# A change to a kernel

A Trainium2 kernel in Tile for eight cores. Each change is traced through the code before it is run; then its result is given, and at the end why.

## The inputs

From the reference program:

~~~python
kernel_name = 'mk_adj_preln_d2_adj_r2_426c06'
_drawn_inputs = setup_float32
def setup_float32(seed: int=0):
    np.random.seed(seed)
    _w = jnp.asarray
    def _rec_inputs():
        import jax
        import jax.numpy as jnp
        _gk = jax.random.key(0)
        x = -0.000929 + 1 * jax.random.normal(jax.random.fold_in(_gk, 1), (8192, 64), jnp.float32)
        _a = jax.random.bernoulli(jax.random.fold_in(_gk, 2), 0.000244141, (8192, 8192))
        _a = jnp.logical_or(_a, jnp.eye(8192, dtype=bool))
        _af = _a.astype(jnp.float32)
        _af = _af * jax.random.uniform(jax.random.fold_in(_gk, 3), (8192, 8192), jnp.float32, 0.05, 1)
        adj = _af
        return (x, adj)
    x, adj = _rec_inputs()
    def _L0_gnn_setup():
        import jax, jax.numpy as jnp
        import numpy as np
        HOP = 2
        N = 8192
        HIDDEN = 64
        key = jax.random.key(0)
        k1, k2, k3 = jax.random.split(key, 3)
        user_embs = jax.random.normal(k1, (N, HIDDEN), dtype=jnp.float32)
        adj = jax.random.uniform(k2, (N, N), dtype=jnp.float32)
        limit = float(np.sqrt(6.0 / (2 * HIDDEN + HIDDEN)))
        W = jax.random.uniform(k3, (HOP, 2 * HIDDEN, HIDDEN), dtype=jnp.float32, minval=-limit, maxval=limit)
        return {'user_embs': user_embs, 'adj': adj, 'W': W}
    _L0_gnn_all = _L0_gnn_setup()
    _L0_gnn_in = {k: v for k, v in _L0_gnn_all.items() if k in ('W',)}
    del _L0_gnn_all
    def _L1_gnn_setup():
        import jax, jax.numpy as jnp
        import numpy as np
        N = 8192
        NFEAT = 64
        NHID = 64
        key = jax.random.key(0)
        k1, k2, k3, k4 = jax.random.split(key, 4)
        x = jax.random.normal(k1, (N, NFEAT), dtype=jnp.float32)
        adj_matrix = jax.random.uniform(k2, (N, N), dtype=jnp.float32)
        degree_norm = jax.random.uniform(k3, (N, 1), dtype=jnp.float32)
        W = jax.random.normal(k4, (NFEAT, NHID), dtype=jnp.float32) / np.sqrt(NFEAT)
        b = jnp.zeros((NHID,), dtype=jnp.float32)
        return {'x': x, 'adj_matrix': adj_matrix, 'degree_norm': degree_norm, 'W': W, 'b': b}
    _L1_gnn_all = _L1_gnn_setup()
    _L1_gnn_in = {k: v for k, v in _L1_gnn_all.items() if k in ('W', 'b')}
    del _L1_gnn_all
    return {'x': x, 'adj': adj, 'L0_gnn_W': _L0_gnn_in['W'], 'L1_gnn_W': _L1_gnn_in['W'], 'L1_gnn_b': _L1_gnn_in['b']}
def setup_float32(seed=0):
    import zlib
    import numpy as np
    out = dict(_drawn_inputs(seed))
    spreads = {'L1_gnn_b': (0.0, 0.1)}
    factors = {}
    for name, (base, spread) in spreads.items():
        noise = np.random.default_rng([zlib.crc32(name.encode()), seed]).standard_normal(out[name].shape)
        drawn = base * np.exp(spread * noise) if base else spread * noise
        out[name] = jnp.asarray(drawn.astype(out[name].dtype))
    for name, factor in factors.items():
        out[name] = (out[name] * factor).astype(out[name].dtype)
    return out
def setup_inputs():
    return {k: jnp.asarray(v).astype(jnp.bfloat16) for k, v in setup_float32(0).items()}
~~~

## The kernel

This version passes the check below.

~~~python
import concourse.bass as bass
import concourse.tile as tile
from concourse import mybir
from concourse.masks import make_identity
BF = mybir.dt.bfloat16
FP = mybir.dt.float32
ALU = mybir.AluOpType
ACT = mybir.ActivationFunctionType
ENG = mybir.EngineType
GROUPS = [list(range(8))]
EPS = 1e-5
def input_shard_spec():
    return {}
def kernel(tc, ins, outs):
    nc = tc.nc
    x, adj, W0, W1, bias = (ins[k] for k in ("x", "adj", "L0_gnn_W", "L1_gnn_W", "L1_gnn_b"))
    out = outs[0]
    pid_sp = nc.sync.partition_id()
    adj_v = adj[:, :].rearrange("(q i s) (b f) -> s b i q f", i=32, s=64, b=4)
    x_v = x[:, :].rearrange("(p s) f -> p s f", s=64)
    out_v = out[:, :].rearrange("(p r s) f -> p r s f", r=8, s=8)
    with (
        tc.sbuf_pool(name="const", bufs=1) as const,
        tc.sbuf_pool(name="big", bufs=1) as big,
        tc.sbuf_pool(name="stage", bufs=3) as stage,
        tc.sbuf_pool(name="work", bufs=2) as work,
        tc.psum_pool(name="hop", bufs=4) as hop,
        tc.psum_pool(name="misc", bufs=2) as misc,
    ):
        Y1 = const.tile([128, 8, 512], BF, name="Y1")
        Y2 = [const.tile([128, 8, 128], BF, name="Y2_%d" % i) for i in range(3)]
        Y2 += [const.tile([128, 8, 64], BF, name="Y2_%d" % i) for i in (3, 4)]
        H3 = [const.tile([128, 8, 128], BF, name="H3_%d" % i) for i in range(4)]
        dests = [Y1] + Y2 + H3
        xo = const.tile([128, 8, 64], BF, name="xo")
        nc.sync.dma_start(out=xo[:], in_=x_v[:, bass.ds(pid_sp * 8, 8), :])
        wl = const.tile([128, 5, 64], BF, name="wl")
        for hh in range(2):
            sl = slice(64 * hh, 64 * hh + 64)
            nc.gpsimd.dma_start(out=wl[sl, 0:4, :], in_=W0[:, :, :].rearrange("k (u f) m -> f (k u) m", f=64))
            nc.gpsimd.dma_start(out=wl[sl, 4, :], in_=W1[:, :])
        brow = const.tile([1, 2, 64], BF, name="brow")
        for hh in range(2):
            nc.gpsimd.dma_start(out=brow[:, hh, :], in_=bias[None, :])
        ident = const.tile([128, 128], BF, name="ident")
        make_identity(nc, ident[:])
        mhalf = const.tile([128, 8], FP, name="mhalf")
        nc.gpsimd.memset(mhalf[:], -0.5)
        ones = const.tile([128, 128], BF, name="ones")
        nc.gpsimd.memset(ones[:], 1.0)
        sel = const.tile([128, 128], FP, name="sel")
        nc.gpsimd.memset(sel[:], 0.0)
        nc.gpsimd.memset(sel[0:64, 0:64], 1.0 / 32)
        nc.gpsimd.memset(sel[64:128, 64:128], 1.0 / 32)
        BD = const.tile([128, 6, 128], BF, name="BD")
        nc.gpsimd.memset(BD[:], 0.0)
        for hh in range(2):
            sl = slice(64 * hh, 64 * hh + 64)
            nc.scalar.copy(BD[sl, 0:5, sl], wl[sl, :, :])
            nc.scalar.mul(BD[sl, 5, sl], wl[sl, 4, :], -1.0)
        W0T, W0B, W1T, W1B, WL, WNEG = (BD[:, k, :] for k in range(6))
        AT = big.tile([128, 32, 8, 256], BF, name="AT")
        AT32 = AT[:].bitcast(FP)
        with (
            tc.collective(replica_groups=GROUPS, shared_outs=[d[:] for d in dests], sems=len(dests) + 4) as cc,
            tc.manual_schedule(engines={ENG.PE, ENG.DVE}),
        ):
            sem_of = {id(d): s for d, s in zip(dests, cc.sems)}
            def exchange(dst, src, sem=None):
                if sem is None:
                    sem, dst = sem_of[id(dst)], dst[:]
                inc = cc.remote_dma_broadcast_einops(dst, src, remote_sem=sem, repeat="R p f -> S p R f")
                cc.wait_inc(sem, inc, acquire=[dst])
            def load_pair(s, u):
                st = stage.tile([128, 2, 2048], BF, tag="st", name="st")
                for b in range(4):
                    nc.sync.dma_start(
                        out=st[32 * b:32 * b + 32, :, :],
                        in_=adj_v[bass.ds(pid_sp * 8 + s, 1), b, :, 2 * u:2 * u + 2, :].rearrange("o i q f -> (o i) q f"),
                    )
                return st
            def transpose_q(st, s, u, v):
                g = (s % 2) * 4 + s // 2
                q = 2 * u + v
                nc.vector.transpose(
                    out=AT32[:, :, g, 32 * q:32 * q + 32],
                    in_=st[:, v, :].bitcast(FP).rearrange("p (j J) -> p J j", J=32),
                )
            deg = hop.tile([128, 512], FP, tag="deg", name="deg", bufs=1)
            def mask(t, k):
                mk = work.tile([128, 4, 2, 256], BF, tag="mk", name="mk")
                nc.vector.tensor_scalar(mk[:], AT[:, 4 * k:4 * k + 4, t::4, :], 0.0, None, ALU.not_equal)
                return mk
            deg_state = {"first": True}
            def deg_mm(mk, t, k):
                for jj in range(4):
                    for half in range(2):
                        for par in range(2):
                            c = 2 * half + par
                            nc.tensor.matmul(
                                deg[32 * c:32 * c + 32, 128 * t:128 * t + 128], ones[:, 0:32],
                                mk[:, jj, half, par::2],
                                start=(t == 0 and k == 0 and jj == 0), stop=(t == 3 and k == 7 and jj == 3),
                                skip_group_check=True,
                            )
            def hop_mm(pt, lhsT, J, par, t, halves=(0, 1), cols=(0, 128), start=False, stop=False):
                for half in halves:
                    nc.tensor.matmul(
                        pt[64 * half:64 * half + 64, cols[0]:cols[1]], lhsT,
                        AT[:, J, half * 4 + t, 2 * cols[0] + par:2 * cols[1]:2],
                        start=start, stop=stop, skip_group_check=True,
                    )
            def hop1(pt, t, halves=(0, 1), cols=(0, 128), stop=True):
                for s in range(64):
                    R, sp = s // 8, s % 8
                    hop_mm(pt, Y1[:, R, 64 * sp:64 * sp + 64], s // 2, s % 2, t, halves, cols, stop=(stop and s == 63))
            def hop23(pt, Y, slots, t, start=False, stop=False):
                n = len(slots)
                for R in range(8):
                    for z, sp in enumerate(slots):
                        s = 8 * R + sp
                        first = R == 0 and z == 0
                        last = R == 7 and z == n - 1
                        hop_mm(pt, Y[:, R, 64 * z:64 * z + 64], s // 2, s % 2, t, start=start and first, stop=stop and last)
            def layernorm_relu(src, n, hout):
                st6 = work.tile([128, n, 6], FP, tag="ln6_%d" % n, name="ln6")
                mv = work.tile([128, n, 2], FP, tag="lnmv_%d" % n, name="lnmv")
                for i in range(n):
                    nc.vector.bn_stats(st6[:, i, :], src[:, i, :])
                for i in range(n):
                    nc.vector.bn_aggr(mv[:, i, :], st6[:, i, :])
                ve = work.tile([128, n], FP, tag="lnve_%d" % n, name="lnve")
                nc.vector.tensor_scalar(ve[:], mv[:, :, 1], EPS, None, ALU.add)
                rs = work.tile([128, n], FP, tag="lnrs_%d" % n, name="lnrs")
                nc.gpsimd.tensor_tensor(rs[:], ve[:], mhalf[:, 0:n], ALU.pow)
                cen = work.tile([128, n, 64], FP, tag="lnc_%d" % n, name="lnc", bufs=2 if n == 2 else 1)
                for i in range(n):
                    nc.vector.tensor_scalar(cen[:, i, :], src[:, i, :], mv[:, i, 0:1], 0.0, ALU.subtract, ALU.max)
                for i in range(n):
                    nc.vector.tensor_scalar(hout[:, i, :], cen[:, i, :], rs[:, i:i + 1], None, ALU.mult)
            h0 = const.tile([128, 8, 64], BF, name="h0")
            layernorm_relu(xo, 8, h0)
            h0T = const.tile([128, 4, 128], BF, name="h0T")
            ps = misc.tile([128, 512], BF, tag="m", name="ps_t")
            for t in range(4):
                nc.tensor.transpose(ps[:, t * 128:(t + 1) * 128], h0[:, 2 * t:2 * t + 2, :], ident[:])
            nc.scalar.copy(h0T[:].rearrange("p a b -> p (a b)"), ps[:])
            ps = misc.tile([128, 512], FP, tag="m", name="ps_y")
            for t in range(4):
                nc.tensor.matmul(ps[:, t * 128:(t + 1) * 128], h0T[:, t, :], W0T, start=True, stop=True)
            y1 = const.tile([128, 512], BF, name="y1")
            nc.scalar.copy(y1[:], ps[:])
            exchange(Y1, y1[:])
            x1T = const.tile([128, 4, 128], BF, name="x1T")
            y2 = const.tile([128, 4, 128], BF, name="y2")
            pt2 = [hop.tile([128, 128], FP, tag="hop", name="hop2") for _ in range(4)]
            def residual1(t):
                pt = hop.tile([128, 128], FP, tag="hop1", name="hop1", bufs=1)
                nc.tensor.matmul(pt[:], W0B, h0T[:, t, :], start=True, stop=False, skip_group_check=True)
                return pt
            def finish1(pt, t, halves, dst):
                if halves == (0, 1):
                    nc.scalar.activation(x1T[:, t, :], pt[:], ACT.Tanh)
                    ps = misc.tile([128, 128], FP, tag="m", name="ps_y2")
                    nc.tensor.matmul(ps[:], x1T[:, t, :], W1T, start=True, stop=True)
                    nc.scalar.copy(y2[:, t, :], ps[:])
                    exchange(dst, y2[:, t, :])
                else:
                    h = halves[0]
                    sl = slice(64 * h, 64 * h + 64)
                    nc.scalar.activation(x1T[sl, t, :], pt[sl, :], ACT.Tanh)
                    ps = misc.tile([128, 64], FP, tag="m", name="ps_y2")
                    nc.tensor.matmul(ps[:], x1T[sl, t, :], BD[sl, 2, sl], start=True, stop=True)
                    nc.scalar.copy(y2[:, t, sl], ps[:])
                    exchange(dst, y2[:, t, sl])
            def hop2(tp, t, stop=False):
                slots = ((0, 1), (2, 3), (4, 5), (6,), (7,))[tp]
                hop23(pt2[t], Y2[tp], slots, t, start=(tp == 0), stop=stop)
            def load_group(t, mask_t=None):
                k = 0
                for s in (2 * t, 2 * t + 1):
                    for u in range(2):
                        st = load_pair(s, u)
                        for v in range(2):
                            transpose_q(st, s, u, v)
                            if mask_t is not None:
                                deg_mm(mask(mask_t, k), mask_t, k)
                                k += 1
            load_group(0)
            pt = residual1(0)
            hop1(pt, 0)
            finish1(pt, 0, (0, 1), Y2[0])
            load_group(1, 0)
            hop2(0, 0)
            pt = residual1(1)
            hop1(pt, 1)
            finish1(pt, 1, (0, 1), Y2[1])
            load_group(2, 1)
            hop2(0, 1)
            hop2(1, 0)
            hop2(1, 1)
            pt = residual1(2)
            hop1(pt, 2)
            finish1(pt, 2, (0, 1), Y2[2])
            for u in range(2):
                st = load_pair(6, u)
                for v in range(2):
                    transpose_q(st, 6, u, v)
            hop2(0, 2)
            hop2(1, 2)
            for t in range(3):
                hop2(2, t)
            pt = residual1(3)
            hop1(pt, 3, (0,))
            finish1(pt, 3, (0,), Y2[3])
            st = load_pair(7, 0)
            for v in range(2):
                transpose_q(st, 7, 0, v)
            hop1(pt, 3, (1,), (0, 64), stop=False)
            st = load_pair(7, 1)
            for v in range(2):
                transpose_q(st, 7, 1, v)
            for t in range(3):
                hop2(3, t)
            hop1(pt, 3, (1,), (64, 128))
            finish1(pt, 3, (1,), Y2[4])
            mks = []
            for t in range(3):
                hop2(t, 3)
            hop2(3, 3)
            for k in range(8):
                deg_mm(mask(2, k), 2, k)
            for t in range(4):
                nc.tensor.matmul(pt2[t][:], W1B, x1T[:, t, :], start=False, stop=False, skip_group_check=True)
            xn = const.tile([128, 8, 64], FP, name="xn")
            h3 = const.tile([128, 8, 64], BF, name="h3")
            for t in range(4):
                hop2(4, t, stop=True)
                x2T = work.tile([128, 128], BF, tag="x2T", name="x2T")
                nc.scalar.activation(x2T[:], pt2[t][:], ACT.Tanh)
                ps = misc.tile([128, 128], BF, tag="m", name="ps_x2")
                nc.tensor.transpose(ps[:], x2T[:], ident[:])
                sl = slice(2 * t, 2 * t + 2)
                nc.vector.tensor_tensor(xn[:, sl, :], ps[:].rearrange("p (a b) -> p a b", a=2), xo[:, sl, :], ALU.add)
                layernorm_relu(xn[:, sl, :], 2, h3[:, sl, :])
                exchange(H3[t], h3[:, sl, :].rearrange("p a b -> p (a b)"))
            pt3 = [hop.tile([128, 128], FP, tag="hop", name="hop3") for _ in range(4)]
            def hop3(tp, t, stop=False):
                hop23(pt3[t], H3[tp], (2 * tp, 2 * tp + 1), t, start=(tp == 0), stop=stop)
            for t in range(4):
                hop3(0, t)
            h3T = const.tile([128, 4, 128], BF, name="h3T")
            ps = misc.tile([128, 512], BF, tag="m", name="ps_t3")
            for t in range(4):
                nc.tensor.transpose(ps[:, t * 128:(t + 1) * 128], h3[:, 2 * t:2 * t + 2, :], ident[:])
            nc.scalar.copy(h3T[:].rearrange("p a b -> p (a b)"), ps[:])
            for t in range(4):
                hop3(1, t)
            for k in range(8):
                deg_mm(mask(3, k), 3, k)
            dpart = const.tile([128, 512], FP, name="dpart")
            nc.scalar.copy(dpart[:], deg[:])
            hop3(2, 0)
            hop3(2, 1)
            ps = misc.tile([128, 512], FP, tag="m", name="ps_d")
            nc.tensor.matmul(ps[:], sel[:], dpart[:], start=True, stop=True)
            dsc = const.tile([128, 512], FP, name="dsc")
            nc.vector.tensor_scalar(dsc[:], ps[:], 1.0, None, ALU.max)
            nc.vector.reciprocal(dsc[:], dsc[:])
            nc.scalar.sqrt(dsc[:], dsc[:])
            hop3(2, 2)
            hop3(2, 3)
            og = const.tile([128, 4, 128], BF, name="og")
            for t in range(4):
                hop3(3, t, stop=True)
                nb = work.tile([128, 128], BF, tag="nb", name="nb")
                nc.vector.tensor_tensor(nb[:], pt3[t][:], dsc[:, t * 128:(t + 1) * 128], ALU.mult)
                ps = misc.tile([128, 128], FP, tag="m", name="ps_o")
                nc.tensor.matmul(ps[:], ones[0:1, :], brow[:].rearrange("o a b -> o (a b)"), start=True, stop=False)
                nc.tensor.matmul(ps[:], h3T[:, t, :], WL, start=False, stop=False)
                nc.tensor.matmul(ps[:], nb[:], WNEG, start=False, stop=True)
                nc.vector.scalar_tensor_tensor(
                    og[:, t, :], ps[:], 0.0, xn[:, 2 * t:2 * t + 2, :].rearrange("p a b -> p (a b)"), ALU.max, ALU.add)
                G = Y1[:, :, 128 * t:128 * t + 128]
                exchange(G, og[:, t, :], cc.sems[len(dests) + t])
                nc.sync.dma_start(
                    out=out_v[:, :, 2 * t:2 * t + 2, :].rearrange("p r s f -> p r (s f)"), in_=G)
~~~

## The check

Each version is built for the chip and then run in the instruction-level simulator with its race detector on. The run must end, and the outputs must be finite and agree with the reference within bounds. A version can fail by a data race, a semaphore race, a deadlock, NaN or inf, wrong values, a read of memory that it has not written, or a refusal by the build. The simulator fills memory that was never written with NaN and refuses most reads of bytes that still belong to an earlier tile. Tile gives a tile its slot at its first write; tiles of one tag take their slots in the order in which the code first writes them, while other ready work may be reordered; a deadlock over slots is found when the kernel is built.

## Change 1, to the kernel above

~~~diff
--- before.py
+++ after.py
@@ -22,16 +22,18 @@
     with (
         tc.sbuf_pool(name="const", bufs=1) as const,
         tc.sbuf_pool(name="big", bufs=1) as big,
-        tc.sbuf_pool(name="stage", bufs=3) as stage,
         tc.sbuf_pool(name="work", bufs=2) as work,
         tc.psum_pool(name="hop", bufs=4) as hop,
         tc.psum_pool(name="misc", bufs=2) as misc,
     ):
         Y1 = const.tile([128, 8, 512], BF, name="Y1")
-        Y2 = [const.tile([128, 8, 128], BF, name="Y2_%d" % i) for i in range(3)]
-        Y2 += [const.tile([128, 8, 64], BF, name="Y2_%d" % i) for i in (3, 4)]
-        H3 = [const.tile([128, 8, 128], BF, name="H3_%d" % i) for i in range(4)]
-        dests = [Y1] + Y2 + H3
+        Y2 = [const.tile([128, 8, 64], BF, name="Y2_%d" % i) for i in range(8)]
+        stages = [const.tile([128, 2, 2048], BF, name="st_%d" % i) for i in range(3)]
+        nst = [0]
+        H3 = [stages[1][:].rearrange("p a b -> p (a b)")[:, 1024 * i:1024 * i + 1024].rearrange(
+            "p (r f) -> p r f", r=8) for i in range(4)]
+        G = stages[0][:].rearrange("p a b -> p (a b)").rearrange("p (r f) -> p r f", r=8)
+        dests = [Y1[:]] + [y[:] for y in Y2] + H3
         xo = const.tile([128, 8, 64], BF, name="xo")
         nc.sync.dma_start(out=xo[:], in_=x_v[:, bass.ds(pid_sp * 8, 8), :])
         wl = const.tile([128, 5, 64], BF, name="wl")
@@ -48,10 +50,16 @@
         nc.gpsimd.memset(mhalf[:], -0.5)
         ones = const.tile([128, 128], BF, name="ones")
         nc.gpsimd.memset(ones[:], 1.0)
-        sel = const.tile([128, 128], FP, name="sel")
+        sel = const.tile([128, 2], FP, name="sel")
         nc.gpsimd.memset(sel[:], 0.0)
-        nc.gpsimd.memset(sel[0:64, 0:64], 1.0 / 32)
-        nc.gpsimd.memset(sel[64:128, 64:128], 1.0 / 32)
+        nc.gpsimd.memset(sel[0:64, 0:1], 1.0 / 32)
+        nc.gpsimd.memset(sel[64:128, 1:2], 1.0 / 32)
+        identf = const.tile([128, 128], FP, name="identf")
+        make_identity(nc, identf[:])
+        rep = const.tile([8, 4, 128], FP, name="rep")
+        nc.gpsimd.tensor_copy(
+            rep[:].rearrange("k t (h f) -> k t h f", h=2),
+            identf[0:8, 0:8].rearrange("k (t h) -> k t h", h=2).unsqueeze(3).to_broadcast([8, 4, 2, 64]))
         BD = const.tile([128, 6, 128], BF, name="BD")
         nc.gpsimd.memset(BD[:], 0.0)
         for hh in range(2):
@@ -59,39 +67,37 @@
             nc.scalar.copy(BD[sl, 0:5, sl], wl[sl, :, :])
             nc.scalar.mul(BD[sl, 5, sl], wl[sl, 4, :], -1.0)
         W0T, W0B, W1T, W1B, WL, WNEG = (BD[:, k, :] for k in range(6))
-        AT = big.tile([128, 32, 8, 256], BF, name="AT")
+        AT = big.tile([128, 8, 32, 256], BF, name="AT")
         AT32 = AT[:].bitcast(FP)
         with (
-            tc.collective(replica_groups=GROUPS, shared_outs=[d[:] for d in dests], sems=len(dests) + 4) as cc,
+            tc.collective(replica_groups=GROUPS, shared_outs=dests + [G], sems=len(dests) + 4) as cc,
             tc.manual_schedule(engines={ENG.PE, ENG.DVE}),
         ):
-            sem_of = {id(d): s for d, s in zip(dests, cc.sems)}
-            def exchange(dst, src, sem=None):
-                if sem is None:
-                    sem, dst = sem_of[id(dst)], dst[:]
+            S_Y1, S_Y2, S_H3, S_G = cc.sems[0], cc.sems[1:9], cc.sems[9:13], cc.sems[13:17]
+            def exchange(dst, src, sem):
                 inc = cc.remote_dma_broadcast_einops(dst, src, remote_sem=sem, repeat="R p f -> S p R f")
                 cc.wait_inc(sem, inc, acquire=[dst])
-            def load_pair(s, u):
-                st = stage.tile([128, 2, 2048], BF, tag="st", name="st")
+            def load_transpose(s, u, w):
+                g = (s % 2) * 4 + s // 2
+                st = stages[nst[0] % 3]
+                nst[0] += 1
                 for b in range(4):
                     nc.sync.dma_start(
-                        out=st[32 * b:32 * b + 32, :, :],
-                        in_=adj_v[bass.ds(pid_sp * 8 + s, 1), b, :, 2 * u:2 * u + 2, :].rearrange("o i q f -> (o i) q f"),
+                        out=st[32 * b:32 * b + 32, 0:w, :],
+                        in_=adj_v[bass.ds(pid_sp * 8 + s, 1), b, :, u:u + w, :].rearrange("o i q f -> (o i) q f"),
                     )
-                return st
-            def transpose_q(st, s, u, v):
-                g = (s % 2) * 4 + s // 2
-                q = 2 * u + v
-                nc.vector.transpose(
-                    out=AT32[:, :, g, 32 * q:32 * q + 32],
-                    in_=st[:, v, :].bitcast(FP).rearrange("p (j J) -> p J j", J=32),
-                )
+                for v in range(w):
+                    nc.vector.transpose(
+                        out=AT32[:, g, :, 32 * (u + v):32 * (u + v) + 32],
+                        in_=st[:, v, :].bitcast(FP).rearrange("p (j J) -> p J j", J=32),
+                    )
+                    yield
             deg = hop.tile([128, 512], FP, tag="deg", name="deg", bufs=1)
             def mask(t, k):
-                mk = work.tile([128, 4, 2, 256], BF, tag="mk", name="mk")
-                nc.vector.tensor_scalar(mk[:], AT[:, 4 * k:4 * k + 4, t::4, :], 0.0, None, ALU.not_equal)
+                mk = work.tile([128, 2, 4, 256], BF, tag="mk", name="mk", bufs=3)
+                nc.vector.tensor_scalar(
+                    mk[:], AT[:, t::4, 4 * k:4 * k + 4, :], 0.0, None, ALU.not_equal)
                 return mk
-            deg_state = {"first": True}
             def deg_mm(mk, t, k):
                 for jj in range(4):
                     for half in range(2):
@@ -99,29 +105,22 @@
                             c = 2 * half + par
                             nc.tensor.matmul(
                                 deg[32 * c:32 * c + 32, 128 * t:128 * t + 128], ones[:, 0:32],
-                                mk[:, jj, half, par::2],
+                                mk[:, half, jj, par::2],
                                 start=(t == 0 and k == 0 and jj == 0), stop=(t == 3 and k == 7 and jj == 3),
                                 skip_group_check=True,
                             )
-            def hop_mm(pt, lhsT, J, par, t, halves=(0, 1), cols=(0, 128), start=False, stop=False):
-                for half in halves:
-                    nc.tensor.matmul(
-                        pt[64 * half:64 * half + 64, cols[0]:cols[1]], lhsT,
-                        AT[:, J, half * 4 + t, 2 * cols[0] + par:2 * cols[1]:2],
-                        start=start, stop=stop, skip_group_check=True,
-                    )
-            def hop1(pt, t, halves=(0, 1), cols=(0, 128), stop=True):
-                for s in range(64):
-                    R, sp = s // 8, s % 8
-                    hop_mm(pt, Y1[:, R, 64 * sp:64 * sp + 64], s // 2, s % 2, t, halves, cols, stop=(stop and s == 63))
             def hop23(pt, Y, slots, t, start=False, stop=False):
                 n = len(slots)
                 for R in range(8):
                     for z, sp in enumerate(slots):
                         s = 8 * R + sp
-                        first = R == 0 and z == 0
-                        last = R == 7 and z == n - 1
-                        hop_mm(pt, Y[:, R, 64 * z:64 * z + 64], s // 2, s % 2, t, start=start and first, stop=stop and last)
+                        for half in range(2):
+                            nc.tensor.matmul(
+                                pt[64 * half:64 * half + 64, 0:128], Y[:, R, 64 * z:64 * z + 64],
+                                AT[:, half * 4 + t, s // 2, s % 2::2],
+                                start=start and R == 0 and z == 0, stop=stop and R == 7 and z == n - 1,
+                                skip_group_check=True,
+                            )
             def layernorm_relu(src, n, hout):
                 st6 = work.tile([128, n, 6], FP, tag="ln6_%d" % n, name="ln6")
                 mv = work.tile([128, n, 2], FP, tag="lnmv_%d" % n, name="lnmv")
@@ -150,92 +149,73 @@
                 nc.tensor.matmul(ps[:, t * 128:(t + 1) * 128], h0T[:, t, :], W0T, start=True, stop=True)
             y1 = const.tile([128, 512], BF, name="y1")
             nc.scalar.copy(y1[:], ps[:])
-            exchange(Y1, y1[:])
+            exchange(Y1[:], y1[:], S_Y1)
+            x1 = const.tile([128, 4, 128], BF, name="x1")
+            nc.gpsimd.memset(x1[:], 0.0)
             x1T = const.tile([128, 4, 128], BF, name="x1T")
-            y2 = const.tile([128, 4, 128], BF, name="y2")
+            nc.gpsimd.memset(x1T[:], 0.0)
+            y2 = const.tile([128, 8, 64], BF, name="y2")
             pt2 = [hop.tile([128, 128], FP, tag="hop", name="hop2") for _ in range(4)]
-            def residual1(t):
-                pt = hop.tile([128, 128], FP, tag="hop1", name="hop1", bufs=1)
-                nc.tensor.matmul(pt[:], W0B, h0T[:, t, :], start=True, stop=False, skip_group_check=True)
-                return pt
-            def finish1(pt, t, halves, dst):
-                if halves == (0, 1):
-                    nc.scalar.activation(x1T[:, t, :], pt[:], ACT.Tanh)
-                    ps = misc.tile([128, 128], FP, tag="m", name="ps_y2")
-                    nc.tensor.matmul(ps[:], x1T[:, t, :], W1T, start=True, stop=True)
-                    nc.scalar.copy(y2[:, t, :], ps[:])
-                    exchange(dst, y2[:, t, :])
-                else:
-                    h = halves[0]
-                    sl = slice(64 * h, 64 * h + 64)
-                    nc.scalar.activation(x1T[sl, t, :], pt[sl, :], ACT.Tanh)
-                    ps = misc.tile([128, 64], FP, tag="m", name="ps_y2")
-                    nc.tensor.matmul(ps[:], x1T[sl, t, :], BD[sl, 2, sl], start=True, stop=True)
-                    nc.scalar.copy(y2[:, t, sl], ps[:])
-                    exchange(dst, y2[:, t, sl])
-            def hop2(tp, t, stop=False):
-                slots = ((0, 1), (2, 3), (4, 5), (6,), (7,))[tp]
-                hop23(pt2[t], Y2[tp], slots, t, start=(tp == 0), stop=stop)
-            def load_group(t, mask_t=None):
-                k = 0
-                for s in (2 * t, 2 * t + 1):
-                    for u in range(2):
-                        st = load_pair(s, u)
-                        for v in range(2):
-                            transpose_q(st, s, u, v)
-                            if mask_t is not None:
-                                deg_mm(mask(mask_t, k), mask_t, k)
-                                k += 1
-            load_group(0)
-            pt = residual1(0)
-            hop1(pt, 0)
-            finish1(pt, 0, (0, 1), Y2[0])
-            load_group(1, 0)
-            hop2(0, 0)
-            pt = residual1(1)
-            hop1(pt, 1)
-            finish1(pt, 1, (0, 1), Y2[1])
-            load_group(2, 1)
-            hop2(0, 1)
-            hop2(1, 0)
-            hop2(1, 1)
-            pt = residual1(2)
-            hop1(pt, 2)
-            finish1(pt, 2, (0, 1), Y2[2])
-            for u in range(2):
-                st = load_pair(6, u)
-                for v in range(2):
-                    transpose_q(st, 6, u, v)
-            hop2(0, 2)
-            hop2(1, 2)
+            def hop1(s):
+                t, half = s // 2, s % 2
+                sl = slice(64 * half, 64 * half + 64)
+                pt = hop.tile([128, 64], FP, tag="hop1", name="hop1", bufs=1)
+                nc.tensor.matmul(pt[:], h0T[:, t, :], BD[:, 1, sl], start=True, stop=False, skip_group_check=True)
+                for c in range(64):
+                    R, sp = c // 8, c % 8
+                    nc.tensor.matmul(
+                        pt[:], AT[:, half * 4 + t, c // 2, c % 2::2], Y1[:, R, 64 * sp:64 * sp + 64],
+                        start=False, stop=(c == 63), skip_group_check=True)
+                nc.scalar.activation(x1[:, t, sl], pt[:], ACT.Tanh)
+                ps = misc.tile([128, 128], BF, tag="m", name="ps_x1")
+                nc.tensor.transpose(ps[:], x1[:, t, :], ident[:])
+                nc.scalar.copy(x1T[sl, t, :], ps[sl, :])
+                ps = misc.tile([128, 64], FP, tag="m", name="ps_y2")
+                nc.tensor.matmul(ps[:], x1T[:, t, :], BD[:, 2, sl], start=True, stop=True)
+                nc.scalar.copy(y2[:, s, :], ps[:])
+                exchange(Y2[s][:], y2[:, s, :], S_Y2[s])
+            def hop2(sp, t, stop=False):
+                hop23(pt2[t], Y2[sp], (sp,), t, start=(sp == 0), stop=stop)
+            masks = [(t, k) for t in range(4) for k in range(8)]
+            made = []
+            def flush_masks(n=None):
+                for _ in range(len(made) if n is None else n):
+                    deg_mm(*made.pop(0))
+            def make_mask():
+                t, k = masks.pop(0)
+                made.append((mask(t, k), t, k))
+            done2 = set()
+            for s in range(8):
+                quota = 3 if 2 <= s <= 6 else 0
+                pieces = ((0, 2), (2, 2)) if s < 7 else ((0, 2), (2, 1), (3, 1))
+                for u, w in pieces:
+                    for _ in load_transpose(s, u, w):
+                        if quota and 2 * masks[0][0] + 1 < s:
+                            make_mask()
+                            quota -= 1
+                hop1(s)
+                for t in range((s + 1) // 2):
+                    for sp in range(min(s, 7)):
+                        if (sp, t) not in done2 and s < 7:
+                            hop2(sp, t)
+                            done2.add((sp, t))
+                flush_masks()
             for t in range(3):
-                hop2(2, t)
-            pt = residual1(3)
-            hop1(pt, 3, (0,))
-            finish1(pt, 3, (0,), Y2[3])
-            st = load_pair(7, 0)
-            for v in range(2):
-                transpose_q(st, 7, 0, v)
-            hop1(pt, 3, (1,), (0, 64), stop=False)
-            st = load_pair(7, 1)
-            for v in range(2):
-                transpose_q(st, 7, 1, v)
+                hop2(6, t)
+            for sp in range(4):
+                hop2(sp, 3)
             for t in range(3):
-                hop2(3, t)
-            hop1(pt, 3, (1,), (64, 128))
-            finish1(pt, 3, (1,), Y2[4])
-            mks = []
-            for t in range(3):
-                hop2(t, 3)
-            hop2(3, 3)
-            for k in range(8):
-                deg_mm(mask(2, k), 2, k)
-            for t in range(4):
                 nc.tensor.matmul(pt2[t][:], W1B, x1T[:, t, :], start=False, stop=False, skip_group_check=True)
             xn = const.tile([128, 8, 64], FP, name="xn")
             h3 = const.tile([128, 8, 64], BF, name="h3")
-            for t in range(4):
-                hop2(4, t, stop=True)
+            for _ in range(4):
+                make_mask()
+            for t in range(4):
+                if t == 3:
+                    for sp in range(4, 7):
+                        hop2(sp, 3)
+                    nc.tensor.matmul(pt2[3][:], W1B, x1T[:, 3, :], start=False, stop=False, skip_group_check=True)
+                hop2(7, t, stop=True)
                 x2T = work.tile([128, 128], BF, tag="x2T", name="x2T")
                 nc.scalar.activation(x2T[:], pt2[t][:], ACT.Tanh)
                 ps = misc.tile([128, 128], BF, tag="m", name="ps_x2")
@@ -243,33 +223,53 @@
                 sl = slice(2 * t, 2 * t + 2)
                 nc.vector.tensor_tensor(xn[:, sl, :], ps[:].rearrange("p (a b) -> p a b", a=2), xo[:, sl, :], ALU.add)
                 layernorm_relu(xn[:, sl, :], 2, h3[:, sl, :])
-                exchange(H3[t], h3[:, sl, :].rearrange("p a b -> p (a b)"))
+                exchange(H3[t], h3[:, sl, :].rearrange("p a b -> p (a b)"), S_H3[t])
+            flush_masks()
+            while masks:
+                for _ in range(min(4, len(masks))):
+                    make_mask()
+                if len(masks) > 8:
+                    flush_masks()
+                else:
+                    break
             pt3 = [hop.tile([128, 128], FP, tag="hop", name="hop3") for _ in range(4)]
             def hop3(tp, t, stop=False):
                 hop23(pt3[t], H3[tp], (2 * tp, 2 * tp + 1), t, start=(tp == 0), stop=stop)
             for t in range(4):
                 hop3(0, t)
+            flush_masks()
+            while masks:
+                for _ in range(min(4, len(masks))):
+                    make_mask()
+                flush_masks()
+            dpart = const.tile([128, 512], FP, name="dpart")
+            nc.scalar.copy(dpart[:], deg[:])
+            for t in range(4):
+                hop3(1, t)
+            dn = misc.tile([128, 8], FP, tag="m", name="ps_dn")
+            for t in range(4):
+                nc.tensor.matmul(dn[:, 2 * t:2 * t + 2], dpart[:, 128 * t:128 * t + 128], sel[:], start=True, stop=True)
+            dnat = const.tile([128, 8], FP, name="dnat")
+            nc.vector.tensor_scalar(dnat[:], dn[:], 1.0, None, ALU.max)
+            nc.gpsimd.tensor_tensor(dnat[:], dnat[:], mhalf[:], ALU.pow)
             h3T = const.tile([128, 4, 128], BF, name="h3T")
             ps = misc.tile([128, 512], BF, tag="m", name="ps_t3")
             for t in range(4):
                 nc.tensor.transpose(ps[:, t * 128:(t + 1) * 128], h3[:, 2 * t:2 * t + 2, :], ident[:])
             nc.scalar.copy(h3T[:].rearrange("p a b -> p (a b)"), ps[:])
-            for t in range(4):
-                hop3(1, t)
-            for k in range(8):
-                deg_mm(mask(3, k), 3, k)
-            dpart = const.tile([128, 512], FP, name="dpart")
-            nc.scalar.copy(dpart[:], deg[:])
             hop3(2, 0)
             hop3(2, 1)
-            ps = misc.tile([128, 512], FP, tag="m", name="ps_d")
-            nc.tensor.matmul(ps[:], sel[:], dpart[:], start=True, stop=True)
-            dsc = const.tile([128, 512], FP, name="dsc")
-            nc.vector.tensor_scalar(dsc[:], ps[:], 1.0, None, ALU.max)
-            nc.vector.reciprocal(dsc[:], dsc[:])
-            nc.scalar.sqrt(dsc[:], dsc[:])
+            dps = misc.tile([8, 128], FP, tag="m", name="ps_dt")
+            nc.tensor.transpose(dps[:], dnat[:], identf[:])
+            drow = const.tile([8, 128], FP, name="drow")
+            nc.scalar.copy(drow[:], dps[:])
             hop3(2, 2)
             hop3(2, 3)
+            drep = misc.tile([128, 512], FP, tag="m", name="ps_dr")
+            for t in range(4):
+                nc.tensor.matmul(drep[:, 128 * t:128 * t + 128], rep[:, t, :], drow[:], start=True, stop=True)
+            dsc = const.tile([128, 512], FP, name="dsc")
+            nc.scalar.copy(dsc[:], drep[:])
             og = const.tile([128, 4, 128], BF, name="og")
             for t in range(4):
                 hop3(3, t, stop=True)
@@ -281,7 +281,8 @@
                 nc.tensor.matmul(ps[:], nb[:], WNEG, start=False, stop=True)
                 nc.vector.scalar_tensor_tensor(
                     og[:, t, :], ps[:], 0.0, xn[:, 2 * t:2 * t + 2, :].rearrange("p a b -> p (a b)"), ALU.max, ALU.add)
-                G = Y1[:, :, 128 * t:128 * t + 128]
-                exchange(G, og[:, t, :], cc.sems[len(dests) + t])
-                nc.sync.dma_start(
-                    out=out_v[:, :, 2 * t:2 * t + 2, :].rearrange("p r s f -> p r (s f)"), in_=G)
+                exchange(G[:, :, 128 * t:128 * t + 128], og[:, t, :], S_G[t])
+                if t % 2 == 1:
+                    nc.sync.dma_start(
+                        out=out_v[:, :, 2 * t - 2:2 * t + 2, :].rearrange("p r s f -> p r (s f)"),
+                        in_=G[:, :, 128 * t - 128:128 * t + 128])
~~~

### Trace

1. Hunks in order.
 - Pools: `stage` goes. Three const tiles `stages` replace it. `H3` becomes four slices of `stages[1]`, `G` a view of `stages[0]`, and `Y2` eight tiles [128, 8, 64].
 - `sel` becomes [128, 2]; `identf` and `rep` are new.
 - `AT` becomes [128, 8, 32, 256]. There are 17 semaphores, passed to `exchange` explicitly.
 - `load_transpose` is a generator that yields after each DVE transpose.
 - `mask`: tag `mk` gets `bufs=3`. `hop_mm` is folded into `hop23`.
 - `hop1(s)` puts rows on partitions, then transposes into `x1T`.
 - The main loop has a mask queue, `made`.
 - `make_mask` is called four times before the layer-2 tail; a `while masks` loop follows it.
 - The degree scale goes through `dn`, `dps` and `drep` in tag `m`.
 - Output goes through `G`, two quarters per DMA.

2. Space is tight, so in bytes per partition.
 - `AT` 131072, `Y1` 8192, `Y2` 8192, `stages` 24576: 172032.
 - xo 1024, wl 640, brow 256, ident 256, mhalf 32, ones 256, sel 8, identf 512, rep 2048, BD 1536: 178600.
 - h0 1024, h0T 1024, y1 1024, x1 1024, x1T 1024, y2 1024, xn 2048, h3 1024, dpart 2048, dnat 32, h3T 1024, drow 512, dsc 2048, og 1024: 194504.
 - work: mk 3 x 4096 = 12288; size-8 layernorm 384+128+64+64+2048 = 2688; size-2 layernorm 96+32+16+16+1024 = 1184; x2T 512; nb 512: 211688.
 
 The SBUF page of the Trainium skill gives about 208 KiB usable, about 212,800 bytes. About 1.1 KB remains; rounding the few tiny tiles up to 32 bytes costs under 0.3 KB. It fits. PSUM: hop 4 + deg 1 + hop1 1 + misc 2 = 8 banks, full and legal.

3. Can a peer write `H3` into `stages[1]` while this core still stages adjacency there? Loads number 7 x 2 + 3 = 17, so indices 0 to 16; index 16 uses 16 % 3 = 1 and index 15 uses slot 0. A peer sends `H3[t]` only after `hop2(7, t, stop=True)`, which needs `Y2[7]` from all cores. This core sends that part after `hop1(7)`, whose matmuls read the last transposes' output. Those transposes have by then read `stages[1]`. The chain orders it. `G` follows `H3` and is ordered too.

4. `hop1`. The stationary operand `AT[:, half * 4 + t, c // 2, c % 2::2]` is [128, 128] and the moving one [128, 64], so `pt` is rows by features. The residual `h0T[:, t, :]` with `BD[:, 1, sl]` picks the right half. `x1` and `x1T` are memset before the half-filled reads, and `BD[:, 2, sl]` is zero outside its own rows. Values hold.

5. `hop2` coverage. At s=1, (0,0). At s=3, t in 0,1 and sp in 0..2. At s=6, t in 0..2 and sp up to 5. Then `hop2(6, t)`, then sp 0..3 for t=3, then 4..6 at `t == 3`, and 7 for all. Every pair occurs once. sp=0 is first for each t, so `start` clears its own bank first. Only groups already loaded are read: `range((s + 1) // 2)` closes it.

6. Degree. `dn[p, 2t+h]` sums the 64 partitions of half h over 32, that is, both parities. `dps` is [8, 128], and `rep[k, t, 64h+f]` is 1 where k = 2t+h, so `drep[64h+f, 128t+p]` is the scale of row p. This matches the layout of `pt3`. `identf` is fp32 like `dnat`; the GpSimd operands are all in SBUF. Legal.

7. Mask counts in the main loop. `quota` is 3 for s = 2..6. At s=2, `2*0+1 < 2` holds, and three of four yields make a mask. At s=4 the queue gives (0,6), (0,7), (1,0); 3 < 4 admits the last. After s=6, 15 masks have been made and each step ended with `flush_masks()`. Three slots suffice there: PE's path to the flush in each step needs only transposes and masks that DVE can issue. `made` is empty after s=7.

8. The tail now runs:
 `for _ in range(4):` / `make_mask()`
 on DVE, masks 15 to 18, with three slots for `mk`. Masks 15, 16, 17 take the three. Mask 18 must wait for the release of mask 15, whose readers are the matmuls of `deg_mm(mk, t, k)`. Where are these issued? Only in `flush_masks()` after the whole `for t in range(4)` loop.

9. Can PE reach that flush while DVE stands at mask 18? `tc.manual_schedule(engines={ENG.PE, ENG.DVE})` keeps both engines in code order.
 - t=0: `hop2(7, 0)`, Tanh on ACT, transpose into `ps_x2`, one slot of tag `m`. The next instruction, `nc.vector.tensor_tensor(xn[:, sl, :], ps[:]...`, is on DVE behind mask 18.
 - t=1: the second transpose takes the other `m` slot, free after the last `ps_y2` copy.
 - t=2: `hop2(7, 2)` runs, then the third transpose needs the slot of t=0, since `misc` has `bufs=2`. Its only reader is that DVE add, which has not run.
 
 PE stops at the third transpose; the degree matmuls stand behind it. The cycle: DVE mask 18 -> PE `deg_mm` of mask 15 -> PE transpose t=2 -> DVE add t=0 -> DVE mask 18.

10. Could another engine break it? The masks are `nc.vector` and the add is `nc.vector`; ACT only supplies `x2T`. No other reader releases either tag. The order in which tiles of one tag take slots follows the code as well, so mask 18 cannot be served otherwise.

11. The later batches, briefly. 13 masks remain; four are made, leaving 9 > 8, and flushed at once. The fourth there waits only on the first mask's matmuls, which PE reaches directly. The next four precede `hop3(0, t)`, which needs no later DVE work: the layernorms stand earlier on DVE, and the `pt2` slots are released by ACT. Only the first batch closes a cycle.

12. Weighing: space fits narrowly, aliasing and values hold. The batch of four masks against three slots, with the consumer behind transposes that need DVE, is a cycle on any schedule that keeps PE and DVE in code order. The slot deadlock would be found at the build. The remaining doubt is how strictly the manual schedule holds DVE's order, and the narrow space total.

Verdict before the run: it deadlocks (chance of passing: 8 in 100).

### Result

The version deadlocked.

~~~text
concourse.bass_interp.DeadlockException: Deadlock detected!
Tile mk_1612 (needed by I-1613, InstTensorScalarPtr from kernel.py::98) is waiting for a slot of tag 'mk' (without tag= or offset=, a tile's tag is its name) of pool 'work' (bufs=3); all of that tag's slots are held by mk_1606, mk_1608, mk_1610.
Tile ps_x2_1708 (needed by I-1709, InstMatmult from kernel.py::222) is waiting for a slot of tag 'm' of pool 'misc' (bufs=2); all of that tag's slots are held by ps_x2_1632, ps_x2_1670.
If the tiles on a line above must be live at the same time, raise bufs= for their tag or give some of them another tag.
Core 0, ins I-1634, InstTensorTensor from kernel.py::224 deadlocked waiting for instruction I-1613, InstTensorScalarPtr from kernel.py::98 to start in instruction I-1634
Core 0, ins I-1637, InstBNStats from kernel.py::128 deadlocked waiting for instruction I-1634, InstTensorTensor from kernel.py::224 to complete in instruction I-1637
Core 0, ins I-1638, InstBNStats from kernel.py::128 deadlocked waiting for instruction I-1634, InstTensorTensor from kernel.py::224 to complete in instruction I-1638
Core 0, ins I-1638, InstBNStats from kernel.py::128 deadlocked waiting for instruction I-1637, InstBNStats from kernel.py::128 to start in instruction I-1638
Core 0, ins I-1639, InstBNStatsAggregate from kernel.py::130 deadlocked waiting for instruction I-1637, InstBNStats from kernel.py::128 to complete in instruction I-1639
Core 0, ins I-1639, InstBNStatsAggregate from kernel.py::130 deadlocked waiting for instruction I-1638, InstBNStats from kernel.py::128 to start in instruction I-1639
Core 0, ins I-1640, InstBNStatsAggregate from kernel.py::130 deadlocked waiting for instruction I-1639, InstBNStatsAggregate from kernel.py::130 to start in instruction I-1640
Core 0, ins I-1642, InstTensorScalarPtr from kernel.py::132 deadlocked waiting for instruction I-1640, InstBNStatsAggregate from kernel.py::130 to complete in instruction I-1642
[cut]
~~~

## Trying a fix

Steps 8 and 9 found it. mk_1612 is mask 18, held out by mk_1606, mk_1608 and mk_1610; ps_x2_1708 is the t=2 transpose, behind ps_x2_1632 and ps_x2_1670. I-1634 is the t=0 add behind I-1613. The batch must match three slots; a fourth buffer would need 4096 bytes.

~~~diff
--- before.py
+++ after.py
@@ -209,5 +209,5 @@
             xn = const.tile([128, 8, 64], FP, name="xn")
             h3 = const.tile([128, 8, 64], BF, name="h3")
-            for _ in range(4):
+            for _ in range(3):
                 make_mask()
             for t in range(4):
~~~

Masks 15 to 17 take the three slots, so DVE reaches the t=0 add and frees a slot of `m` before PE's third transpose. Then 14 masks remain: four leave 10 and are flushed, four leave 6 and wait over `hop3(0, t)`, then four and two. Each fourth mask waits only for matmuls that PE reaches without later DVE work. Space is unchanged. A hidden race on the reused `stages` or a value error remains the risk, a modest one. Chance of passing: 86 in 100.

The patched version was refused by the build.

~~~text
(TensorScalarPtr: I-427)Source Kernel "test_kernel:timed_kernel"File "kernel.py",line 98 [INTERNAL_ERROR] [NCC_IXCG967] Value that is out-of-bounds for corresponding ISA field found: bound check failure assigning 32768 to 16-bit field `isa_static_pattern.step_elem[IdxMemPtn]`
~~~

### A second try, on top of the first

The run shows the first deadlock gone; the build now refuses an operand that the deadlock had hidden. The message names I-427, `TensorScalarPtr`, line 98, the mask's `tensor_scalar`: 32768 does not fit the 16-bit `step_elem`. Change 1 made `AT` [128, 8, 32, 256], so `AT[:, t::4, 4 * k:4 * k + 4, :]` steps 4 groups of 32 * 256 = 8192 bf16 elements, 32768 in all. Before, a group was 256 elements and the same `t::4` stepped 1024. The SBUF page of the Trainium skill names this limit. The trace missed it. A repair can avoid the step over four groups: one instruction per half indexes the group and keeps the new layout. The other reads and writes of `AT` fix one group, and their largest later step is 256 elements.

~~~diff
--- before.py
+++ after.py
@@ -96,6 +96,7 @@
             def mask(t, k):
                 mk = work.tile([128, 2, 4, 256], BF, tag="mk", name="mk", bufs=3)
-                nc.vector.tensor_scalar(
-                    mk[:], AT[:, t::4, 4 * k:4 * k + 4, :], 0.0, None, ALU.not_equal)
+                for half in range(2):
+                    nc.vector.tensor_scalar(
+                        mk[:, half, :, :], AT[:, 4 * half + t, 4 * k:4 * k + 4, :], 0.0, None, ALU.not_equal)
                 return mk
             def deg_mm(mk, t, k):
~~~

Half 0 reads group t and half 1 reads group t + 4, the two that `t::4` selected, each as 1024 contiguous elements, so the step of 32768 disappears and `mk` holds the same values. Both writes go to one tile; the slot count, the order of masks and the space are unchanged. DVE gets 32 more instructions. Another refusal, a race on `stages` or a wrong value could still show, since no run has yet reported past this refusal. Chance of passing: 88 in 100.

The patched version passed the check.

The run confirms that both faults are gone under the check; the patched version was not run on a chip. The patch cures both. It gives up one mask made ahead of the layer-2 tail and the single instruction per mask; the new `AT` layout, the mask queue and the reused `stages` stay. Neither hunk was tested alone to a pass.

## Why change 1 failed

The deciding rule is slot release under fixed engine order, from the code and the first message. Before the change each `mask` call stood inside its own `deg_mm` call, so a mask's readers followed it at once in PE's order and two slots were enough. `range(3)` removes this cycle.

A second fault lay behind it. An operand's later dims are steps held in 16-bit fields, and the SBUF page of the Trainium skill gives 32768 elements as too large. That refusal comes at code generation, which the first build never reached because it stopped at the slot deadlock, so the first message could not show it. In the old layout [128, 32, 8, 256] the group was the next-to-last dim, and the largest step of the mask's operand was 2048 elements, between two values of J. Moving the group outside the 32 column pairs multiplied its step by 32.

On a chip. The build stops while the instructions are being ordered, so no program exists and nothing reaches a chip.

The trace in hindsight. The verdict was right: steps 8 and 9 decided it. Step 7's count holds, so 17 masks remain before the tail. Step 11's "Only the first batch closes a cycle" now has a run behind it: the patched version keeps the later batches of four against three slots and passes, though it enters them with 14 masks left where the failing version had 13.

The first result settled the doubt about how strictly DVE order is kept. The patched version keeps the same tiles, so the narrow space total in step 2 fits. What the trace left out was the mask's operand: step 1 notes the new shape of `AT`, and no step works out what `t::4` then steps over. The forecast for the first fix named a race or a value error as the remaining risk, and the build refused the operand.

To carry over. When masks or other tiles are made in a batch ahead of their consumers under a manual schedule, count the batch against `bufs`, then check whether the engine that frees the first tile must first pass work that waits on the engine making the last one. When a tile's dims are reordered, work out the element step of each strided slice again and compare it with the 16-bit field.
